# A change to a kernel

A Trainium2 kernel in raw Bass. Each change is traced through the code before it is run; then its result is given, and at the end why.

## The inputs

From the reference program:

~~~python
kernel_name = 'mk_decoder_preln_d2_seqx_r8_2e7b72'
~~~

The reference program's inputs, by name, type and shape:

~~~text
x: float32 [128, 64, 128]
ctx_1024: float32 [128, 64, 128]
mask_BxSxS2_ff0: float32 [128, 64, 64]
L0_attn_Wq: float32 [128, 1024]
L0_attn_Wkv: float32 [128, 128]
L0_attn_Wout: float32 [1024, 128]
L0_attn_bout: float32 [128]
L0_attn_rel_emb: float32 [32, 16]
L0_xattn_Wq: float32 [128, 128]
L0_xattn_bq: float32 [128]
L0_xattn_Wk: float32 [128, 128]
L0_xattn_bk: float32 [128]
L0_xattn_Wv: float32 [128, 128]
L0_xattn_bv: float32 [128]
L0_xattn_Wo: float32 [128, 128]
L0_xattn_bo: float32 [128]
L0_ffn_clip_x: float32 [1]
L0_ffn_clip_down: float32 [1]
L0_ffn_w_gate: float32 [352, 128]
L0_ffn_w_up: float32 [352, 128]
L0_ffn_w_down: float32 [128, 352]
L1_attn_norm1_w: float32 [128]
L1_attn_norm2_w: float32 [128]
L1_attn_g_wq: float32 [128, 128]
L1_attn_g_kv_down: float32 [128, 32]
L1_attn_g_k_up: float32 [32, 32]
L1_attn_g_v_up: float32 [32, 32]
L1_attn_g_wo: float32 [128, 128]
L1_attn_l_wq: float32 [128, 128]
L1_attn_l_wk: float32 [128, 32]
L1_attn_l_wv: float32 [128, 32]
L1_attn_l_wo: float32 [128, 128]
L1_xattn_Wq: float32 [128, 1024]
L1_xattn_bq: float32 [1024]
L1_xattn_Wk: float32 [128, 1024]
L1_xattn_bk: float32 [1024]
L1_xattn_Wv: float32 [128, 1024]
L1_xattn_bv: float32 [1024]
L1_xattn_Wo: float32 [1024, 128]
L1_xattn_bo: float32 [128]
L1_ffn_weight: float32 [128, 128]
L1_ffn_aux_weight1: float32 [128, 128]
L1_ffn_aux_weight2: float32 [128, 128]
L1_ffn_bias: float32 [128]
~~~

## The kernel

This version passes the check below. Parts that the changes do not touch are left out, as marked.

~~~python
from contextlib import ExitStack
import numpy as np
import concourse.bass as bass
from concourse import mybir
F32 = mybir.dt.float32
BF16 = mybir.dt.bfloat16
ALU = mybir.AluOpType
ACT = mybir.ActivationFunctionType
AX = mybir.AxisListType
P = 128
D = 128
S = 64
HEADS = 16
DH = 64
# ... lines 15 to 59 left out
CW = sum(w for _, _, w in CONSTS.values())
def after(eng, sem, t, back=0, per=1):
    if isinstance(t, int) and t - back < 0:
        return
    eng.wait_ge(sem, (t - back + 1) * per)
def gate(k, eng):
    eng.sem_inc(k["gates"], 1)
def landed(eng, sems, t, s, back=0):
    if isinstance(t, int) and t - back < 0:
        return
    eng.wait_ge(sems[s], (t - s - back) * 8 + 16)
def skewed(eng, n, pieces, unroll=2, whole_blocks=False):
    deepest = max(lag for lag, _ in pieces)
    start = min(-(-(deepest + 4) // unroll) * unroll, n)
    def step(u, parity):
        for lag, piece in pieces:
            t = u - lag
            if not isinstance(t, int) or 0 <= t < n:
                piece(t, (parity - lag) % unroll)
    for u in range(start):
        step(u, u % unroll)
    if start < n:
        if whole_blocks:
            eng.addr_align(256, max_nops=0)
        with eng.Fori(start // unroll, n // unroll) as i:
            for m in range(unroll):
                step(i * unroll + m, m)
    for u in range(n, n + deepest):
        step(u, u % unroll)
def tile_of(tensor, t):
    return tensor[:, t * D:(t + 1) * D] if isinstance(t, int) else tensor[:, bass.ds(t * D, D)]
# ... lines 91 to 128 left out
def load_late_weights(k, sp, loaded):
# ... lines 130 to 134 left out
    for to, frm in parts:
        sp.dma_start(to, frm, allow_slow_non_contiguous=True).then_inc(loaded, 16)
    sp.wait_ge(loaded, 16 * len(parts))
def setup(k, res, first):
# ... lines 139 to 141 left out
    k["X"] = sb("x", [P, k["NT"] * D])
    k["H"] = sb("h", [P, k["NT"] * D])
# ... lines 144 to 173 left out
    with ExitStack() as ctx:
# ... lines 175 to 202 left out
        def load(dst, src):
            loads.append((dst, src))
        load(k["constant"][:, :], dr["constants"])
        load(rel[:, :], dr["L0_attn_rel_emb"])
        load(k["a_wq"][:, :], dr["L0_attn_Wq"])
        for c in range(2):
            load(k["a_wkk"][:, c, :], dr["L0_attn_Wkv"][:, 0:DH])
        load(k["a_wv"][:, :], dr["L0_attn_Wkv"][:, DH:2 * DH])
        load(k["a_wo"][:, :, :], dr["L0_attn_Wout"].rearrange("(c p) n -> p c n", p=P))
        load(xwo[:, :, :], dr["L1_xattn_Wo"].rearrange("(c p) n -> p c n", p=P))
        load(k["l_bias"][:, :], dr["L1_ffn_bias"].rearrange("(p a) -> p a", a=1))
        for n, name in enumerate(("L0_attn_bout", "L0_xattn_bo", "L1_xattn_bo")):
            load(rows[0:1, n, :], dr[name].rearrange("(a n) -> a n", a=1))
        for name, dst in (("L0_xattn_Wq", "cwq"), ("L0_xattn_Wk", "cwk"), ("L0_xattn_Wv", "cwv"),
                          ("L0_xattn_Wo", "cwo"), ("L1_ffn_weight", "lw"),
                          ("L1_ffn_aux_weight1", "la1"), ("L1_ffn_aux_weight2", "la2")):
            load(sq[dst][:, :], dr[name])
        for name, dst in (("L0_xattn_bq", k["c_bq"]), ("L0_xattn_bk", k["c_bk"])):
            load(dst[:, :], dr[name].rearrange("(p a) -> p a", a=1))
        load(cbv[:, :], dr["L0_xattn_bv"].rearrange("(p a) -> p a", a=1))
        for n, name in enumerate(("L0_ffn_clip_x", "L0_ffn_clip_down")):
            load(k["f_clip"][:, n:n + 1], dr[name].rearrange("(a n) -> a n", a=1).to_broadcast([P, 1]))
        for n, name in enumerate(("L0_ffn_w_gate", "L0_ffn_w_up")):
            for c, (f0, fn) in enumerate(FCH):
                load(fw[0:fn, 3 * n + c, 0:D], dr[name][f0:f0 + fn, :])
        load(fw[:, 6, :], dr["L0_ffn_w_down"])
        for n, name in enumerate(("L1_attn_norm1_w", "L1_attn_norm2_w")):
            load(nw[:, n:n + 1], dr[name].rearrange("(p a) -> p a", a=1))
        load(raw_s[0][:, 0:D], dr["L1_attn_g_wq"])
        load(kvd[:, :], dr["L1_attn_g_kv_down"])
        load(kvup[:, 0:32], dr["L1_attn_g_k_up"])
        load(kvup[:, 32:64], dr["L1_attn_g_v_up"])
        load(raw_s[1][:, 0:D], dr["L1_attn_l_wq"])
        load(raw_s[1][:, D:D + 32], dr["L1_attn_l_wk"])
        load(raw_s[1][:, D + 32:D + 64], dr["L1_attn_l_wv"])
        for n, name in enumerate(("L1_attn_g_wo", "L1_attn_l_wo")):
            for pair in range(2):
                for q in range(4):
                    load(k["s_wo"][n][pair * 64 + q * 16:pair * 64 + q * 16 + 16, :],
                         dr[name][pair * 64:pair * 64 + 64, :].rearrange("(g r d) c -> r g d c", g=2, d=HD)[q])
        load(xbv[:, :], dr["L1_xattn_bv"].rearrange("(c p) -> p c", p=P))
        with nc.Block() as block:
            @block.sync
            def _(sp):
                sp.dma_start(*loads[0]).then_inc(first_loaded, 16)
                for to, frm in loads[2::2]:
                    sp.dma_start(to, frm, allow_slow_non_contiguous=True).then_inc(loaded, 16)
                for c0 in range(0, k["NT"], 8):
                    n = min(8, k["NT"] - c0)
                    sp.dma_start(k["X"][:, c0 * D:(c0 + n) * D].rearrange("p (t d) -> p t d", d=D),
                                 dr["x"].rearrange("(t p) d -> p t d", p=P)[:, c0:c0 + n, :]).then_inc(x_loaded, 16)
                sp.wait_ge(loaded, 16 * (len(loads) - 2))
                sp.wait_ge(x_loaded, 16 * -(-k["NT"] // 8))
# ... lines 256 to 370 left out
def new_norm(nc, ctx, prefix):
    sb, ps, sem = allocator(nc, ctx, prefix + "n")
    return {"stats": sb("stats", [P, 2, 6]), "mv": sb("mv", [P, 2, 2]), "ve": sb("ve", [P, 2]), "rstd": sb("rstd", [P, 2]),
            "xn": sb("xn", [P, 2, D]), "xT": sb("xT", [P, 2, P]),
            "stats_done": sem("stats"), "mv_done": sem("mean_var"), "ve_done": sem("var_eps"), "rstd_done": sem("rstd"),
            "xn_done": sem("normed"), "xT_psum": sem("xT_psum"), "xT_done": sem("xT")}
# ... lines 377 to 388 left out
def norm_apply(norm, dve, src, t, s):
    after(dve, norm["rstd_done"], t)
    after(dve, norm["xT_psum"], t, 2)
    dve.tensor_scalar(norm["xn"][:, s, :], src, norm["mv"][:, s, 0:1], norm["rstd"][:, s:s + 1],
                      ALU.subtract, ALU.mult).then_inc(norm["xn_done"], 1)
def wide_self_attention(k):
    nc, NT, X = k["nc"], k["NT"], k["X"]
    ident = const(k, "ident")
    scale = float(DH) ** -0.5
    with ExitStack() as ctx:
        sb, ps, sem = allocator(nc, ctx, "sa")
        norm = new_norm(nc, ctx, "sa")
        qT = sb("qT", [P, 2, 8, P])
        kT = sb("kT", [P, 2, P])
        vx = sb("vx", [P, 4, 2, DH])
# ... lines 404 to 407 left out
        pt = sb("pt", [P, 2, 2, 4, 2, S])
# ... lines 409 to 413 left out
        oo = [ps("oo0"), ps("oo1")]
        yy = ps("yy")
        q_psum, q_done, kv_psum, k_done, v_done = sem("q_psum"), sem("q"), sem("kv_psum"), sem("k"), sem("v")
        s_psum, biased, max_done, shifted = sem("scores_psum"), sem("scores"), sem("row_max"), sem("shifted")
        exp_done, sum_done, inv_done, prob_done = sem("exp"), sem("row_sum"), sem("inverse"), sem("probs")
        p_psum, p_done, o_psum, o_done = sem("probsT_psum"), sem("probsT"), sem("outT_psum"), sem("outT")
        y_psum, xb_done, x_done = sem("y_psum"), sem("x_plus_bias"), sem("x")
        with nc.Block() as block:
            @block.tensor
            def _(pe):
                def turn(t, four):
                    s = four % 2
                    after(pe, norm["xn_done"], t)
                    after(pe, k_done, t, 1)
                    after(pe, v_done, t, 1, per=3)
                    pe.transpose(misc[:, 0:P], norm["xn"][:, s, :], ident).then_inc(norm["xT_psum"], 1)
                def key_value(t, four):
                    s = four % 2
                    xT = norm["xT"]
                    after(pe, norm["xT_done"], t)
                    pe.matmul(misc[:, P:2 * P], k["a_wkk"][:, :, :].rearrange("p a b -> p (a b)"), xT[:, s, :], start=True, stop=True)
                    pe.matmul(misc[:, 2 * P:2 * P + DH], xT[:, s, :], k["a_wv"][:, :], start=True, stop=True).then_inc(kv_psum, 1)
                def queries(t, four):
# ... lines 437 to 444 left out
                def scores(t, four):
                    s = four % 2
                    after(pe, q_done, t, per=2)
                    after(pe, k_done, t)
# ... lines 449 to 453 left out
                                last = pe.matmul(qs[e][i, ch * S:(ch + 1) * S], qT[r, s, ch, i], kT[r, s, i], start=True, stop=True)
                    last.then_inc(s_psum, 1)
                def turn_probs(t, four):
                    s = four % 2
                    after(pe, prob_done, t)
                    for e in range(2):
                        after(pe, p_done, t, 1, per=2)
                        for m in range(4):
                            last = pe.transpose(pp[e][:, m * P:(m + 1) * P],
                                                sc[:, s, e, 2 * m:2 * m + 2, :].rearrange("p a b -> p (a b)"), ident)
                        last.then_inc(p_psum, 1)
                def attend(t, four):
                    s = four % 2
                    after(pe, v_done, t, per=3)
                    after(pe, p_done, t, per=2)
                    after(pe, o_done, t, 1, per=2)
                    gate(k, pe)
                    for b in range(2):
                        for u in range(2):
                            for e in range(2):
                                r = slice(u * 64, u * 64 + 64)
                                last = pe.matmul(oo[u][e * 64:e * 64 + 64, :].rearrange("p (m b i) -> p m b i", m=4, b=2)[:, :, b, :],
                                                 vx[r, four, (b + u) % 2, :], pt[r, s, e, :, b, :], start=True, stop=True)
                    last.then_inc(o_psum, 1)
                def output(t, four):
                    s = four % 2
                    after(pe, o_done, t, per=2)
                    after(pe, x_done, t, 1)
# ... lines 482 to 488 stand in the diff
                    s = four % 2
                    after(act, norm["xT_psum"], t)
                    after(act, q_psum, t, 2, per=2)
                    act.activation(norm["xT"][:, s, :], misc[:, 0:P], ACT.Copy).then_inc(norm["xT_done"], 1)
                def key_value(t, four):
                    s = four % 2
                    after(act, kv_psum, t)
                    after(act, s_psum, t, 2)
                    act.activation(kT[:, s, :], misc[:, P:2 * P], ACT.Copy).then_inc(k_done, 1)
                    after(act, o_psum, t, 4)
                    act.activation(vx[:, four, 0, :], misc[:, 2 * P:2 * P + DH], ACT.Copy).then_inc(v_done, 1)
                    for r in range(2):
                        act.activation(vx[r * 64:r * 64 + 64, four, 1, :], misc[64 - r * 64:128 - r * 64, 2 * P:2 * P + DH],
                                       ACT.Copy).then_inc(v_done, 1)
                def queries(t, four):
                    s = four % 2
                    after(act, s_psum, t, 2)
                    for b in range(2):
                        act.wait_ge(q_psum, t * 2 + b + 1)
                        act.activation(qT[:, s, 4 * b:4 * b + 4, :].rearrange("p c i -> p (c i)"), qs[b][:, :], ACT.Copy).then_inc(q_done, 1)
                def exponent(t, four):
                    s = four % 2
                    after(act, shifted, t)
                    act.activation(sc[:, s, :, :, :], sc[:, s, :, :, :], ACT.Exp).then_inc(exp_done, 1)
                def probsT(t, four):
                    s = four % 2
                    after(act, o_psum, t, 2)
                    for e in range(2):
                        act.wait_ge(p_psum, t * 2 + e + 1)
                        act.activation(pt[:, s, e, :, :, :].rearrange("p m b i -> p (m b i)"), pp[e][:, :], ACT.Copy).then_inc(p_done, 1)
                def outT(t, four):
                    s = four % 2
                    after(act, o_psum, t)
# ... lines 522 to 528 stand in the diff
                    norm_measure(k, norm, dve, tile_of(X, t), t, four % 2)
                def apply(t, four):
                    norm_apply(norm, dve, tile_of(X, t), t, four % 2)
                def softmax(t, four):
                    s = four % 2
                    after(dve, s_psum, t)
                    after(dve, p_psum, t, 2, per=2)
                    for e in range(2):
                        dve.scalar_tensor_tensor(out=sc[:, s, e, :, :], in0=qs[e][:, :].rearrange("p (c j) -> p c j", j=S), scalar=scale,
                                                 in1=k["a_bias"][:, e, :, :], op0=ALU.mult, op1=ALU.add).then_inc(biased, 1)
                    v = sc[:, s, :, :, :].rearrange("p e c j -> p (e c) j")
                    after(dve, biased, t, per=2)
                    dve.tensor_reduce(mx[:, s, :], v, AX.X, ALU.max).then_inc(max_done, 1)
                    after(dve, max_done, t)
                    dve.tensor_tensor(v, v, bcast(mx[:, s, :], 2, S), ALU.subtract).then_inc(shifted, 1)
                def sums(t, four):
                    s = four % 2
                    after(dve, exp_done, t)
                    dve.tensor_reduce(sm[:, s, :], sc[:, s, :, :, :].rearrange("p e c j -> p (e c) j"), AX.X, ALU.add).then_inc(sum_done, 1)
                    after(dve, sum_done, t)
                    after(dve, prob_done, t, 2)
                    dve.reciprocal(rs[:, s, :], sm[:, s, :]).then_inc(inv_done, 1)
                def residual(t, four):
                    s = four % 2
                    after(dve, y_psum, t)
                    after(dve, xb_done, t)
                    dve.tensor_tensor(tile_of(X, t), yy[:, 0:D], xb[:, s, :], ALU.add).then_inc(x_done, 1)
                def copy_x(t, four):
                    s = four % 2
                    after(dve, x_done, t, 2)
                    dve.tensor_tensor(xb[:, s, :], tile_of(X, t), k["a_row"][:, :], ALU.add).then_inc(xb_done, 1)
                skewed(dve, NT, [(5, residual), (0, measure), (2, softmax), (0, apply), (4, copy_x), (2, sums)], 4)
            @block.gpsimd
            def _(pool):
# ... lines 563 to 569 left out
                skewed(pool, NT, [(0, rsqrt), (2, normalise)], 4)
def wide_cross_attention(k):
    nc, NT, X = k["nc"], k["NT"], k["X"]
    ident = const(k, "ident")
    scale = float(DH) ** -0.5
    with ExitStack() as ctx:
        sb, ps, sem = allocator(nc, ctx, "xa")
        norm = new_norm(nc, ctx, "xa")
        last = new_norm(nc, ctx, "la")
        th = sb("th", [P, 2, P])
        out = sb("out", [P, 2, D])
        product_psum, tanh_done, back_psum, out_done = sem("product_psum"), sem("tanh"), sem("back_psum"), sem("out")
        stored = [sem(f"stored{s}") for s in range(2)]
        cT = sb("cT", [P, 2, P])
        qT = sb("qT", [P, 2, 8, P])
        kT = sb("kT", [P, 2, 8, P])
        vx = sb("vx", [P, 4, 2, 4, 2, DH])
        sc = sb("sc", [P, 2, 2, 8, S])
        mx = sb("mx", [P, 2, 16])
        sm = sb("sm", [P, 2, 16])
        rs = sb("rs", [P, 2, 16])
        pt = sb("pt", [P, 2, 2, 4, 2, S])
        oT = sb("oT", [P, 2, 2, 4, P])
        xb = sb("xb", [P, 2, D])
        misc = ps("misc")
        qs = [ps("qs0"), ps("qs1")]
        pp = [ps("pp0"), ps("pp1")]
        oo = [ps("oo0"), ps("oo1")]
        yy = ps("yy")
        ctx_in = [sem(f"ctx_in{s}") for s in range(2)]
        q_psum, q_done, k_psum, k_done, v_psum, v_done = sem("q_psum"), sem("q"), sem("k_psum"), sem("k"), sem("v_psum"), sem("v")
        s_psum, max_done, shifted = sem("scores_psum"), sem("row_max"), sem("shifted")
        exp_done, sum_done, inv_done, prob_done = sem("exp"), sem("row_sum"), sem("inverse"), sem("probs")
        p_psum, p_done, o_psum, o_done = sem("probsT_psum"), sem("probsT"), sem("outT_psum"), sem("outT")
        y_psum, xb_done, x_done = sem("y_psum"), sem("x_plus_bias"), sem("x")
        with nc.Block() as block:
            @block.sync
            def _(sp):
                def load(t, s):
                    after(sp, k_psum, t, 2, per=2)
                    after(sp, v_psum, t, 2, per=2)
                    at = slice(t * P, (t + 1) * P) if isinstance(t, int) else bass.ds(t * P, P)
                    sp.dma_start(cT[:, s, :], k["ctxT"][at, :]).then_inc(ctx_in[s], 16)
                def store(t, s):
                    after(sp, out_done, t)
# ... lines 615 to 621 stand in the diff
            def _(pe):
                def turn(t, four):
                    s = four % 2
# ... lines 625 to 661 stand in the diff
                    for b in range(2):
                        after(pe, shifted, t, 1, per=2)
                        for c in range(4):
                            ch = 4 * b + c
                            final = pe.matmul(qs[b][:, c * P:(c + 1) * P], k["x_wq"][:, ch * P:(ch + 1) * P],
                                             norm["xT"][:, s, :], start=True, stop=True)
                        final.then_inc(q_psum, 1)
                def keys(t, four):
# ... lines 670 to 676 stand in the diff
                                             cT[:, s, :], start=True, stop=True)
                        final.then_inc(k_psum, 1)
                def scores(t, four):
                    s = four % 2
                    after(pe, q_done, t, per=2)
                    after(pe, k_done, t, per=2)
                    gate(k, pe)
                    for ch in range(8):
                        for e in range(2):
                            for b in range(2):
                                r, i = slice(e * 64, e * 64 + 64), slice(b * 64, b * 64 + 64)
                                final = pe.matmul(qs[e][i, ch * S:(ch + 1) * S], qT[r, s, ch, i], kT[r, s, ch, i], start=True, stop=True)
                    final.then_inc(s_psum, 1)
# ... lines 690 to 696 stand in the diff
                                                sc[:, s, e, 2 * m:2 * m + 2, :].rearrange("p a b -> p (a b)"), ident)
                        final.then_inc(p_psum, 1)
# ... lines 699 to 705 stand in the diff
                            for u in range(2):
# ... lines 707 to 737 stand in the diff
                    after(act, product_psum, t)
                    after(act, back_psum, t, 2)
# ... lines 740 to 748 stand in the diff
                    act.activation(sc[:, s, :, :, :], sc[:, s, :, :, :], ACT.Exp, scale=scale).then_inc(exp_done, 1)
                def probsT(t, four):
                    s = four % 2
                    after(act, o_psum, t, 2)
                    for e in range(2):
                        act.wait_ge(p_psum, t * 2 + e + 1)
                        act.activation(pt[:, s, e, :, :, :].rearrange("p m b i -> p (m b i)"), pp[e][:, :], ACT.Copy).then_inc(p_done, 1)
                def outT(t, four):
                    s = four % 2
                    after(act, o_psum, t)
# ... lines 759 to 765 stand in the diff
                    norm_measure(k, norm, dve, tile_of(X, t), t, four % 2)
                def apply(t, four):
                    norm_apply(norm, dve, tile_of(X, t), t, four % 2)
                def queries(t, four):
                    s = four % 2
                    after(dve, s_psum, t, 2)
                    for b in range(2):
                        dve.wait_ge(q_psum, t * 2 + b + 1)
                        dve.tensor_tensor(qT[:, s, 4 * b:4 * b + 4, :], qs[b][:, :].rearrange("p (c i) -> p c i", c=4),
                                          bcast(k["x_bq"][:, 4 * b:4 * b + 4], 2, P), ALU.add).then_inc(q_done, 1)
                def keys(t, four):
                    s = four % 2
                    after(dve, s_psum, t, 2)
                    for b in range(2):
                        dve.wait_ge(k_psum, t * 2 + b + 1)
                        dve.tensor_tensor(kT[:, s, 4 * b:4 * b + 4, :], pp[b][:, :].rearrange("p (c i) -> p c i", c=4),
                                          bcast(k["x_bk"][:, 4 * b:4 * b + 4], 2, P), ALU.add).then_inc(k_done, 1)
                def softmax(t, four):
                    s = four % 2
                    after(dve, s_psum, t)
                    for e in range(2):
                        dve.tensor_reduce(mx[:, s, 8 * e:8 * e + 8], qs[e][:, :].rearrange("p (c j) -> p c j", j=S),
                                          AX.X, ALU.max).then_inc(max_done, 1)
                    after(dve, p_psum, t, 2, per=2)
                    for e in range(2):
                        dve.wait_ge(max_done, t * 2 + e + 1)
                        dve.tensor_tensor(sc[:, s, e, :, :], qs[e][:, :].rearrange("p (c j) -> p c j", j=S),
                                          bcast(mx[:, s, 8 * e:8 * e + 8], 2, S), ALU.subtract).then_inc(shifted, 1)
                def sums(t, four):
                    s = four % 2
                    after(dve, exp_done, t)
                    dve.tensor_reduce(sm[:, s, :], sc[:, s, :, :, :].rearrange("p e c j -> p (e c) j"), AX.X, ALU.add).then_inc(sum_done, 1)
                    after(dve, sum_done, t)
                    after(dve, prob_done, t, 2)
                    dve.reciprocal(rs[:, s, :], sm[:, s, :]).then_inc(inv_done, 1)
# ... lines 801 to 807 stand in the diff
                    s = four % 2
                    after(dve, x_done, t, 2)
                    dve.tensor_tensor(xb[:, s, :], tile_of(X, t), k["x_row"][:, :], ALU.add).then_inc(xb_done, 1)
                def measure_last(t, four):
                    after(dve, x_done, t)
                    gate(k, dve)
                    norm_measure(k, last, dve, tile_of(X, t), t, four % 2)
                def apply_last(t, four):
                    norm_apply(last, dve, tile_of(X, t), t, four % 2)
                def finish(t, four):
                    s = four % 2
# ... lines 819 to 826 stand in the diff
                    norm_rsqrt(k, norm, pool, t, four % 2)
                def normalise(t, four):
                    s = four % 2
                    after(pool, inv_done, t)
                    v = sc[:, s, :, :, :].rearrange("p e c j -> p (e c) j")
                    pool.tensor_tensor(v, v, bcast(rs[:, s, :], 2, S), ALU.mult).then_inc(prob_done, 1)
                def rsqrt_last(t, four):
                    norm_rsqrt(k, last, pool, t, four % 2)
                skewed(pool, NT, [(0, rsqrt), (5, rsqrt_last), (2, normalise)], 4)
def narrow_cross_attention(k):
    nc, NT, X = k["nc"], k["NT"], k["X"]
    ident = const(k, "ident")
    quarter = const(k, "head_of_quarter")
    scale = float(HD) ** -0.5
    with ExitStack() as ctx:
        sb, ps, sem = allocator(nc, ctx, "ca")
        norm = new_norm(nc, ctx, "ca")
        cx = sb("cx", [P, 2, D])
        xcT = sb("xcT", [P, 2, 2 * P])
        mask = sb("mask", [P, 2, S])
        qT = sb("qT", [P, 2, P])
        kT = sb("kT", [P, 2, P])
        kz = sb("kz", [P, 2, 4, P])
        vz = sb("vz", [P, 4, 2, 4, 64])
        vo = sb("vo", [P, 2, 32])
        sc = sb("sc", [P, 4, HEADS, S])
        mx = sb("mx", [P, 2, HEADS])
        pt = sb("pt", [P, 2, 8, P])
# ... lines 855 to 866 left out
        xT_psum, xT_done, qkv_psum, q_done, k_done, kz_done = (sem("xcT_psum"), sem("xcT"), sem("qkv_psum"), sem("q"),
                                                               sem("k"), sem("k_blocks"))
        v_done, s_psum, biased, max_done, shifted = (sem("v"), sem("scores_psum"), sem("scores"), sem("row_max"), sem("shifted"))
        exp_done, p_psum, p_done, a_psum, inv_done, o_done = (sem("exp"), sem("probsT_psum"), sem("probsT"),
                                                              sem("outT_psum"), sem("inverse"), sem("outT"))
        y_psum, xb_done, x_done, off_done = sem("y_psum"), sem("x_plus_bias"), sem("x"), sem("offset")
        with nc.Block() as block:
            @block.sync
            def _(sp):
                def load(t, s):
                    at = slice(t * P, (t + 1) * P) if isinstance(t, int) else bass.ds(t * P, P)
                    after(sp, xT_psum, t, 2)
                    sp.dma_start(cx[:, s, :], k["dram"]["ctx_1024"][at, :]).then_inc(ctx_in[s], 16)
                    after(sp, biased, t, 2, per=2)
                    sp.dma_start(mask[:, s, :], k["dram"]["mask"][at, :]).then_inc(mask_in[s], 16)
                def keep(t, s):
                    at = slice(t * P, (t + 1) * P) if isinstance(t, int) else bass.ds(t * P, P)
                    after(sp, xT_done, t)
                    sp.dma_start(k["ctxT"][at, :], xcT[:, s, P:2 * P]).then_inc(kept[s], 16)
                skewed(sp, NT, [(2, keep), (0, load)])
                for s in range(2):
                    sp.wait_ge(kept[s], 16 * len(range(s, NT, 2)))
            @block.tensor
            def _(pe):
                def turn(t, four):
# ... lines 892 to 894 left out
                    after(pe, xT_done, t, 1)
                    after(pe, x_done, t, 7)
                    pe.transpose(m1[:, 0:P], norm["xn"][:, s, :], ident).then_inc(norm["xT_psum"], 1)
                    pe.transpose(m1[:, P:2 * P], cx[:, s, :], ident).then_inc(xT_psum, 1)
                def project(t, four):
                    s = four % 2
                    after(pe, xT_done, t)
                    after(pe, q_done, t, 1)
                    after(pe, k_done, t, 1)
                    after(pe, v_done, t, 1, per=4)
# ... lines 905 to 907 left out
                def scores(t, four):
# ... lines 909 to 919 left out
                def attend(t, four):
                    s = four % 2
                    after(pe, v_done, t, per=4)
                    after(pe, p_done, t, per=2)
                    after(pe, o_done, t, 1)
                    pe.wait_ge(biased, min(t + 4, NT) * 2 if isinstance(t, int) else (t + 4) * 2)
                    gate(k, pe)
                    for b in range(2):
                        for q in range(2):
                            for c in range(4):
                                i = slice(b * 64, b * 64 + 64)
                                pe.matmul(num[c * 32:c * 32 + 32, i], vz[:, four, b, c, q * 16:q * 16 + 32], pt[:, s, 2 * c + q, i],
                                          start=(q == 0), stop=(q == 1))
                    for q in range(2):
                        for c in range(4):
                            last = pe.matmul(den[c * 32:c * 32 + 32, :], vo[:, q, :], pt[:, s, 2 * c + q, :],
                                             start=(q == 0), stop=(q == 1))
                    last.then_inc(a_psum, 1)
                def turn_probs(t, four):
                    after(pe, exp_done, t)
                    for b in range(2):
                        after(pe, p_done, t, 1, per=2)
# ... lines 942 to 946 left out
                def output(t, four):
                    s = four % 2
                    after(pe, o_done, t)
                    after(pe, x_done, t, 1)
                    pe.wait_ge(xT_done, min(t + 7, NT) if isinstance(t, int) else t + 7)
# ... lines 952 to 954 left out
                skewed(pe, NT, [(3, scores), (2, project), (1, turn), (6, attend), (5, turn_probs), (7, output)], 4)
            @block.scalar
            def _(act):
                def turned(t, four):
                    s = four % 2
                    after(act, xT_psum, t)
                    after(act, qkv_psum, t, 2)
                    landed(act, kept, t, s, 2)
                    act.activation(xcT[:, s, :], m1[:, 0:2 * P], ACT.Copy).then_inc(xT_done, 1)
                def queries_keys(t, four):
# ... lines 965 to 967 left out
                    act.activation(kT[:, s, :], m2[:, P:2 * P], ACT.Identity, bias=k["c_bk"][:, 0:1]).then_inc(k_done, 1)
                    after(act, s_psum, t, 2)
                    act.activation(qT[:, s, :], m2[:, 0:P], ACT.Identity, bias=k["c_bq"][:, 0:1], scale=scale).then_inc(q_done, 1)
                def values(t, four):
                    after(act, a_psum, t, 4)
                    for r in range(2):
                        for b in range(2):
                            act.activation(vz[r * 64:r * 64 + 64, four, b, :, :].rearrange("p c (q w) -> p (c q) w", q=2)[:, :, r * HD:r * HD + HD],
                                           m2[b * 64:b * 64 + 64, 2 * P:3 * P].rearrange("p (n e d) -> p n e d", e=2, d=HD)[:, :, r, :],
                                           ACT.Copy).then_inc(v_done, 1)
                def exponent(t, four):
                    after(act, shifted, t)
                    act.activation(sc[:, four, :, :], sc[:, four, :, :], ACT.Exp).then_inc(exp_done, 1)
                def probsT(t, four):
                    s = four % 2
                    after(act, a_psum, t, 2)
                    for b in range(2):
                        act.wait_ge(p_psum, t * 2 + b + 1)
                        act.activation(pt[:, s, 4 * b:4 * b + 4, :].rearrange("p a b -> p (a b)"), pp[b][:, :], ACT.Copy).then_inc(p_done, 1)
                def apply(t, four):
                    s = four % 2
                    after(act, off_done, t)
                    after(act, norm["xT_psum"], t, 2)
# ... lines 991 to 994 left out
                skewed(act, NT, [(2, queries_keys), (1, turned), (2, values), (4, exponent), (5, probsT), (0, apply)], 4)
            @block.vector
            def _(dve):
                def measure(t, four):
# ... lines 999 to 1005 left out
                def softmax(t, four):
# ... lines 1007 to 1024 left out
                def residual(t, four):
# ... lines 1026 to 1028 left out
                    dve.tensor_tensor(tile_of(X, t), m1[:, 2 * P:3 * P], xb[:, s, :], ALU.add).then_inc(x_done, 1)
# ... lines 1030 to 1036 left out
                skewed(dve, NT, [(8, residual), (0, measure), (3, softmax), (6, normalise), (0, offset)], 4)
            @block.gpsimd
            def _(pool):
# ... lines 1040 to 1045 left out
                def blocks(t, four):
                    s = four % 2
                    after(pool, k_done, t)
                    after(pool, s_psum, t, 2)
                    pool.tensor_tensor(kz[:, s, :, :], bcast(kT[:, s, :], 1, 4), bcast(quarter, 2, P), ALU.mult).then_inc(kz_done, 1)
                def copy_x(t, four):
                    after(pool, x_done, t, 2)
                    pool.tensor_tensor(xb[:, four % 2, :], tile_of(X, t), k["c_row"][:, :], ALU.add).then_inc(xb_done, 1)
                skewed(pool, NT, [(4, shift), (0, rsqrt), (2, blocks), (6, copy_x)], 4)
def ffn(k):
    nc, NT, X, H = k["nc"], k["NT"], k["X"], k["H"]
    ident = const(k, "ident")
    NG = NT // GROUP
    GW = GROUP * P
    with ExitStack() as ctx:
        sb, ps, sem = allocator(nc, ctx, "ff")
        HT = sb("hidden", [P, 3, NT * P])
# ... lines 1063 to 1089 left out
        with nc.Block() as block:
            @block.scalar
            def _(act):
                act.activation(sig[:, :], k["f_clip"][:, :], ACT.Exp, scale=-1.0).then_inc(e_done, 1)
                act.activation(identb[:, :], ident, ACT.Copy)
                def apply(g, s):
# ... lines 1096 to 1099 left out
                skewed(act, NG, [(2, apply)], 4)
            @block.vector
            def _(dve):
# ... lines 1103 to 1116 left out
                def largest(g, s):
                    after(dve, normed, g, per=GROUP)
                    cols = slice(g * GW, (g + 1) * GW) if isinstance(g, int) else bass.ds(g * GW, GW)
                    to = xmax[:, g:g + 1] if isinstance(g, int) else xmax[:, bass.ds(g, 1)]
                    dve.tensor_reduce(to, H[:, cols], AX.X, ALU.max, apply_absolute_value=True).then_inc(top_done, 1)
                skewed(dve, NG, [(2, offsets), (0, statistics), (4, largest), (0, mean_variance)], 4)
# ... lines 1123 to 1130 left out
            def _(pool):
# ... lines 1132 to 1138 left out
                skewed(pool, NG, [(0, rsqrt)], 4)
                pool.wait_ge(top_done, NG + 1)
                pool.partition_all_reduce(alltop[:, 0:1], top[:, 0:1], P, bass.bass_isa.ReduceOp.max).then_inc(all_done, 1)
        with ExitStack() as c2:
# ... lines 1143 to 1150 left out
            r1, r2, q_done, t_psum, t_done = sem2("rounded"), sem2("clipped"), sem2("quantised"), sem2("xT_psum"), sem2("xT")
            g_psum, u_psum, s_done, h_done = sem2("gate_psum"), sem2("up_psum"), sem2("silu"), sem2("hidden")
            top2, all2 = sem2("top"), sem2("all_top")
            def group_of(tensor, g):
                return tensor[:, g * GW:(g + 1) * GW] if isinstance(g, int) else tensor[:, bass.ds(g * GW, GW)]
            with nc.Block() as block:
                @block.vector
                def _(dve):
# ... lines 1159 to 1162 left out
                    def hidden(c):
                        f0, fn = FCH[c]
                        def piece(g, s):
                            dve.wait_ge(u_psum, g * 3 + c + 1)
                            dve.wait_ge(s_done, g * 3 + c + 1)
                            cols = slice(g * GW, (g + 1) * GW) if isinstance(g, int) else bass.ds(g * GW, GW)
# ... lines 1169 to 1171 left out
                    def largest(g, s):
                        cols = slice(g * GW, (g + 1) * GW) if isinstance(g, int) else bass.ds(g * GW, GW)
                        at = slice(g, g + 1) if isinstance(g, int) else bass.ds(g, 1)
# ... lines 1175 to 1177 left out
                    skewed(dve, NG, [(5, hidden(0)), (2, integers), (5, hidden(1)), (5, hidden(2)), (6, largest)], 4)
# ... lines 1179 to 1184 left out
                def _(pool):
# ... lines 1186 to 1189 left out
                    skewed(pool, NG, [(1, clipped)], 4)
# ... lines 1191 to 1193 left out
                def _(pe):
                    def turn(g, s):
# ... lines 1196 to 1207 left out
                    skewed(pe, NG, [(3, turn), (4, products)], 4)
                @block.scalar
                def _(act):
                    def scaled(g, s):
                        after(act, q_done, g, 4)
                        act.activation(xr[:, s, :], group_of(H, g), ACT.Copy, bias=MAGIC, scale=sinv[:, 0:1]).then_inc(r1, 1)
                    def turned(g, s):
                        after(act, t_psum, g)
                        after(act, u_psum, g, 2, per=3)
                        act.activation(xqT[:, s % 2, :], tp[s % 2][:, 0:GW], ACT.Copy).then_inc(t_done, 1)
# ... lines 1218 to 1222 left out
                    skewed(act, NG, [(3, turned), (0, scaled), (4, silu)], 4)
        with ExitStack() as c3:
# ... lines 1225 to 1229 left out
            r1, r2, q_done, y_psum, scaled, x_done = sem3("clip_high"), sem3("rounded"), sem3("quantised"), sem3("y_psum"), sem3("scaled"), sem3("x")
            with nc.Block() as block:
                @block.vector
                def _(dve):
                    def clip_high(g, s):
                        cols = slice(g * GW, (g + 1) * GW) if isinstance(g, int) else bass.ds(g * GW, GW)
# ... lines 1236 to 1247 left out
                    def residual_x(g, s):
                        after(dve, scaled, g)
                        dve.tensor_tensor(group_of(X, g), group_of(X, g), yt[:, s, :], ALU.add).then_inc(x_done, 1)
                    skewed(dve, NG, [(0, clip_high), (3, scale_down), (0, clip_low), (3, residual_x)])
                @block.scalar
                def _(act):
                    def integers(g, s):
                        after(act, r2, g, per=3)
                        after(act, y_psum, g, 2)
                        for c, (f0, fn) in enumerate(FCH):
                            act.activation(hq[0:fn, s, c, :], hr[0:fn, s, c, :], ACT.Copy, bias=-MAGIC).then_inc(q_done, 1)
                    skewed(act, NG, [(1, integers)])
                @block.tensor
                def _(pe):
# ... lines 1262 to 1269 left out
                    skewed(pe, NG, [(2, down)])
def narrow_self_attention(k, local):
    nc, NT, X, H = k["nc"], k["NT"], k["X"], k["H"]
# ... lines 1273 to 1279 left out
    with ExitStack() as ctx:
# ... lines 1281 to 1302 left out
        names = ("stats", "mean_var", "var_eps", "rms_var_eps", "rstd", "hidden", "rms_stats", "rms_mean_var", "mean_square", "rms_ve",
                 "rms", "normed", "hT_psum", "hT", "qkv_psum", "cos", "sin", "rotated", "squared", "qk_ms", "qk_mse", "qk_r",
                 "qkn", "v", "qkT_psum", "qT", "k_blocks", "scores_psum", "exp", "av_psum", "inverse", "out",
                 "outT_psum", "outT", "y_psum", "hsum", "x", "zeroed", "masked", "ones")
        sg = {n: sem(n) for n in names}
        late_loaded = sem("late_weights")
        with nc.Block() as block:
            if not local:
                @block.sync
                def _(sp):
                    load_late_weights(k, sp, late_loaded)
            @block.tensor
            def _(pe):
                def turn(t, four):
# ... lines 1317 to 1335 left out
                def scores(t, four):
# ... lines 1337 to 1346 left out
                def attend(t, four):
# ... lines 1348 to 1361 left out
                def output(t, four):
                    s = four % 2
                    after(pe, sg["outT"], t)
# ... lines 1365 to 1367 left out
                skewed(pe, NT, [(4, turn_queries_keys), (6, turn_out), (2, project), (5, attend), (6, output), (1, turn), (4, scores)], 4)
            @block.scalar
            def _(act):
                def turned(t, four):
# ... lines 1372 to 1374 left out
                    act.activation(hT[:, s, :], misc[:, 0:P], ACT.Copy).then_inc(sg["hT"], 1)
                def values(t, four):
# ... lines 1377 to 1379 left out
                    for b in range(2):
                        for e in range(2):
                            act.activation(vz[e * 64:e * 64 + 64, four, :, b, e, 0:HD],
                                           qkv[b * 64:b * 64 + 64, D + 32:D + 64].rearrange("p (n e d) -> p n e d", n=2, e=2)[:, :, e, :],
                                           ACT.Copy).then_inc(sg["v"], 1)
                def queriesT(t, four):
# ... lines 1386 to 1388 left out
                    act.activation(qT[0:32, s, :, :, :].rearrange("p b r i -> p r b i"),
                                   tq[0:32, :].rearrange("p (r b i) -> p r b i", r=4, b=2), ACT.Copy).then_inc(sg["qT"], 1)
                def key_blocks(t, four):
# ... lines 1392 to 1394 left out
                    for g in range(KVG):
                        act.activation(kz[0:32, s, :, g, :], tk[0:32, 0:P].rearrange("p (b j) -> p b j", b=2), ACT.Copy,
                                       scale=groups[0:32, g:g + 1]).then_inc(sg["k_blocks"], 1)
                def exponent(t, four):
# ... lines 1399 to 1404 left out
                def outT(t, four):
                    s = four % 2
                    after(act, sg["outT_psum"], t)
                    act.activation(oT[:, s, :], yy[:, 0:P], ACT.Copy).then_inc(sg["outT"], 1)
                act.wait_ge(sg["ones"], 2)
                skewed(act, NT, [(4, queriesT), (6, outT), (4, key_blocks), (2, values), (1, turned), (4, exponent)], 4)
            @block.vector
            def _(dve):
# ... lines 1413 to 1507 left out
                def residual(t, four):
# ... lines 1509 to 1529 left out
                if local:
                    skewed(dve, NT, [(4, qk_apply), (7, residual), (0, rms_measure), (1, rms_apply), (7, residual_x), (0, rms_mean),
                                     (2, rotate), (0, rms_square), (2, rotate_sum), (0, rms_epsilon), (2, qk_measure),
                                     (5, invert_sums), (2, qk_sum), (5, divide), (2, qk_epsilon)], 4)
                else:
                    skewed(dve, NT, [(4, qk_apply), (7, residual), (0, hidden), (1, normed_hidden), (1, hidden_itself),
# ... lines 1536 to 1538 left out
            def _(pool):
# ... lines 1540 to 1556 left out
                skewed(pool, NT, [(0, rms_rsqrt if local else rsqrt), (2, qk_rsqrt)], 4)
def build(nc, dram, tiles):
    k = {"nc": nc, "dram": dram, "NT": tiles}
# ... lines 1560 to 1592 left out
~~~

## The check

Each version is built for the chip and then run in the instruction-level simulator with its race detector on. The run must end, and the outputs must be finite and agree with the reference within bounds. A version can fail by a data race, a semaphore race, a deadlock, NaN or inf, wrong values, a read of memory that it has not written, or a refusal by the build. The simulator fills memory that was never written with NaN and refuses most reads of bytes that still belong to an earlier tile. The race detector takes semaphore waits and drains, with what follows from them, as order. Queue order serves between TensorE's matmuls and transposes, except in the row-tile case below; on another engine it does not order a compute instruction's write after an earlier compute instruction's read, whatever the distance. It also counts as data races, when nothing orders them, two engines on one PSUM bank and 32-partition quadrant, reads included; two matmuls from different row tiles of one tiling mode into one bank and quadrant; and two Pool instructions in which different Q7 cores both read or both write the same 16 partitions, the cores being counted from each operand's start partition. A wait on an engine's compute instruction covers its earlier compute instructions. Most reads of SBUF or PSUM bytes last written under another tensor's name are refused, padding included.

## Change 1, to the kernel above

~~~diff
--- before.py
+++ after.py
@@ -482,7 +482,7 @@
                     for n in range(8):
                         last = pe.matmul(yy[:, 0:D], oT[:, s, n % 2, n // 2, :], k["a_wo"][:, n, :], start=(n == 0), stop=(n == 7))
                     last.then_inc(y_psum, 1)
-                skewed(pe, NT, [(4, attend), (2, scores), (1, turn), (3, turn_probs), (1, key_value), (1, queries), (4, output)], 4)
+                skewed(pe, NT, [(2, scores), (4, attend), (1, key_value), (1, queries), (3, turn_probs), (4, output), (0, turn)], 4)
             @block.scalar
             def _(act):
                 def turned(t, four):
@@ -522,7 +522,7 @@
                     after(act, y_psum, t, 2)
                     for u in range(2):
                         act.activation(oT[:, s, u, :, :].rearrange("p m i -> p (m i)"), oo[u][:, :], ACT.Copy).then_inc(o_done, 1)
-                skewed(act, NT, [(1, turned), (4, outT), (1, key_value), (1, queries), (2, exponent), (3, probsT)], 4)
+                skewed(act, NT, [(4, outT), (1, key_value), (1, queries), (2, exponent), (3, probsT), (0, turned)], 4)
             @block.vector
             def _(dve):
                 def measure(t, four):
@@ -615,7 +615,7 @@
                     to = k["dram"]["out"]
                     to = to[t * P:(t + 1) * P, :] if isinstance(t, int) else to[bass.ds(t * P, P), :]
                     sp.dma_start(to, out[:, s, :]).then_inc(stored[s], 16)
-                skewed(sp, NT, [(0, load), (10, store)])
+                skewed(sp, NT, [(0, load), (8, store)])
                 for s in range(2):
                     sp.wait_ge(stored[s], 16 * len(range(s, NT, 2)))
             @block.tensor
@@ -625,37 +625,36 @@
                     after(pe, norm["xn_done"], t)
                     after(pe, norm["xT_done"], t, 1)
                     after(pe, last["xT_done"], t, 6)
-                    after(pe, tanh_done, t, 7)
+                    after(pe, tanh_done, t, 6)
                     pe.transpose(misc[:, 0:P], norm["xn"][:, s, :], ident).then_inc(norm["xT_psum"], 1)
                 def turn_last(t, four):
                     s = four % 2
                     after(pe, last["xn_done"], t)
                     after(pe, last["xT_done"], t, 1)
-                    after(pe, tanh_done, t, 2)
+                    after(pe, tanh_done, t, 1)
+                    pe.wait_ge(norm["xT_done"], min(t + 5, NT) if isinstance(t, int) else t + 5)
                     pe.transpose(misc[:, 2 * P:3 * P], last["xn"][:, s, :], ident).then_inc(last["xT_psum"], 1)
                 def product(t, four):
                     s = four % 2
                     after(pe, last["xT_done"], t)
                     after(pe, tanh_done, t, 1)
+                    pe.wait_ge(norm["xT_done"], min(t + 6, NT) if isinstance(t, int) else t + 6)
                     pe.matmul(misc[:, 3 * P:4 * P], k["l_w"][:, :], last["xT"][:, s, :], start=True, stop=True).then_inc(product_psum, 1)
                 def turn_back(t, four):
                     s = four % 2
                     after(pe, tanh_done, t)
                     after(pe, out_done, t, 1)
-                    pe.wait_ge(x_done, min(t + 5, NT) if isinstance(t, int) else t + 5)
+                    pe.wait_ge(x_done, min(t + 2, NT) if isinstance(t, int) else t + 2)
                     pe.transpose(yy[:, 2 * P:3 * P], th[:, s, :], ident).then_inc(back_psum, 1)
                 def values(t, four):
                     s = four % 2
                     landed(pe, ctx_in, t, s)
                     after(pe, o_done, t, 3, per=2)
-                    after(pe, v_done, t, 1, per=2)
+                    after(pe, v_done, t, 1, per=4)
                     wv = k["x_wv"][:, :].rearrange("p (m u c) -> p m u c", m=4, u=2)
-                    for order in range(2):
-                        for r in range(2):
-                            b = (r + order) % 2
-                            final = pe.matmul(oo[order][r * 64:r * 64 + 64, :].rearrange("p (m c) -> p m c", m=4),
-                                             cT[:, s, b * 64:b * 64 + 64], wv[:, :, r, :], start=True, stop=True)
-                        final.then_inc(v_psum, 1)
+                    for u in range(2):
+                        pe.matmul(oo[u][:, :].rearrange("p (m c) -> p m c", m=4), cT[:, s, :], wv[:, :, u, :],
+                                  start=True, stop=True).then_inc(v_psum, 1)
                 def queries(t, four):
                     s = four % 2
                     after(pe, norm["xT_done"], t)
@@ -670,7 +669,7 @@
                     s = four % 2
                     landed(pe, ctx_in, t, s)
                     for b in range(2):
-                        after(pe, p_done, t, 2, per=2)
+                        after(pe, p_done, t, 3, per=2)
                         for c in range(4):
                             ch = 4 * b + c
                             final = pe.matmul(pp[b][:, c * P:(c + 1) * P], k["x_wk"][:, ch * P:(ch + 1) * P],
@@ -690,7 +689,7 @@
                 def turn_probs(t, four):
                     s = four % 2
                     after(pe, prob_done, t)
-                    pe.wait_ge(k_done, 2 * (min(t + 2, NT) if isinstance(t, int) else t + 2))
+                    pe.wait_ge(k_done, 2 * (min(t + 3, NT) if isinstance(t, int) else t + 3))
                     for e in range(2):
                         for m in range(4):
                             final = pe.transpose(pp[e][:, m * P:(m + 1) * P],
@@ -699,7 +698,7 @@
                 def attend(t, four):
                     s = four % 2
                     after(pe, p_done, t, per=2)
-                    pe.wait_ge(v_done, 2 * (min(t + 3, NT) if isinstance(t, int) else t + 3))
+                    pe.wait_ge(v_done, 4 * (min(t + 3, NT) if isinstance(t, int) else t + 3))
                     gate(k, pe)
                     for m in range(4):
                         for b in range(2):
@@ -707,31 +706,30 @@
                                 for e in range(2):
                                     r = slice(u * 64, u * 64 + 64)
                                     final = pe.matmul(oo[u][e * 64:e * 64 + 64, (2 * m + b) * S:(2 * m + b + 1) * S],
-                                                     vx[r, four, (b + u) % 2, m, e, :], pt[r, s, e, m, b, :], start=True, stop=True)
+                                                     vx[r, four, b, m, e, :], pt[r, s, e, m, b, :], start=True, stop=True)
                     final.then_inc(o_psum, 1)
                 def output(t, four):
                     s = four % 2
                     after(pe, o_done, t, per=2)
                     after(pe, x_done, t, 1)
-                    after(pe, out_done, t, 6)
+                    after(pe, out_done, t, 3)
                     for n in range(8):
                         final = pe.matmul(yy[:, 0:D], oT[:, s, n % 2, n // 2, :], k["x_wo"][:, n, :], start=(n == 0), stop=(n == 7))
                     final.then_inc(y_psum, 1)
-                skewed(pe, NT, [(2, scores), (1, turn), (6, turn_last), (7, product), (3, turn_probs), (1, values), (1, queries), (3, attend),
-                                (1, keys), (3, output), (8, turn_back)], 4, whole_blocks=True)
+                skewed(pe, NT, [(2, scores), (4, attend), (6, product), (1, keys), (1, values), (1, queries), (3, turn_probs), (4, output),
+                                (6, turn_back), (5, turn_last), (0, turn)], 4, whole_blocks=True)
             @block.scalar
             def _(act):
                 def turned(t, four):
                     s = four % 2
                     after(act, norm["xT_psum"], t)
-                    after(act, last["xT_psum"], t, 5)
-                    after(act, product_psum, t, 6)
                     after(act, q_psum, t, 2, per=2)
                     act.activation(norm["xT"][:, s, :], misc[:, 0:P], ACT.Copy).then_inc(norm["xT_done"], 1)
                 def turned_last(t, four):
                     s = four % 2
                     after(act, last["xT_psum"], t)
-                    after(act, product_psum, t, 1)
+                    act.wait_ge(norm["xT_psum"], min(t + 6, NT) if isinstance(t, int) else t + 6)
+                    after(act, product_psum, t, 2)
                     act.activation(last["xT"][:, s, :], misc[:, 2 * P:3 * P], ACT.Copy).then_inc(last["xT_done"], 1)
                 def tanh(t, four):
                     s = four % 2
@@ -740,9 +738,11 @@
                     act.activation(th[:, s, :], misc[:, 3 * P:4 * P], ACT.Tanh, bias=k["l_bias"][:, 0:1]).then_inc(tanh_done, 1)
                 def values(t, four):
                     after(act, o_psum, t, 4)
-                    for order in range(2):
-                        act.wait_ge(v_psum, t * 2 + order + 1)
-                        act.activation(vx[:, four, order, :, :, :].rearrange("p m e d -> p (m e d)"), oo[order][:, :], ACT.Copy).then_inc(v_done, 1)
+                    for u in range(2):
+                        act.wait_ge(v_psum, t * 2 + u + 1)
+                        for b in range(2):
+                            act.activation(vx[u * 64:u * 64 + 64, four, b, :, :, :].rearrange("p m e d -> p (m e d)"),
+                                           oo[u][b * 64:b * 64 + 64, :], ACT.Copy).then_inc(v_done, 1)
                 def exponent(t, four):
                     s = four % 2
                     after(act, shifted, t, per=2)
@@ -759,7 +759,7 @@
                     after(act, y_psum, t, 2)
                     for u in range(2):
                         act.activation(oT[:, s, u, :, :].rearrange("p m i -> p (m i)"), oo[u][:, :], ACT.Copy).then_inc(o_done, 1)
-                skewed(act, NT, [(1, turned), (6, turned_last), (7, tanh), (3, probsT), (1, values), (2, exponent), (3, outT)], 4)
+                skewed(act, NT, [(4, outT), (6, tanh), (2, exponent), (1, values), (3, probsT), (0, turned), (5, turned_last)], 4)
             @block.vector
             def _(dve):
                 def measure(t, four):
@@ -801,7 +801,7 @@
                 def residual(t, four):
                     s = four % 2
                     after(dve, y_psum, t)
-                    after(dve, back_psum, t, 5)
+                    after(dve, back_psum, t, 2)
                     after(dve, xb_done, t)
                     dve.tensor_tensor(tile_of(X, t), yy[:, 0:D], xb[:, s, :], ALU.add).then_inc(x_done, 1)
                 def copy_x(t, four):
@@ -819,8 +819,8 @@
                     after(dve, back_psum, t)
                     landed(dve, stored, t, s, 2)
                     dve.tensor_tensor(out[:, s, :], yy[:, 2 * P:3 * P], tile_of(X, t), ALU.add).then_inc(out_done, 1)
-                skewed(dve, NT, [(4, residual), (9, finish), (2, softmax), (0, measure), (5, measure_last), (3, copy_x), (2, sums),
-                                 (1, queries), (0, apply), (5, apply_last), (1, keys)], 4)
+                skewed(dve, NT, [(5, residual), (7, finish), (2, softmax), (0, measure), (5, measure_last), (1, keys), (2, sums),
+                                 (1, queries), (0, apply), (5, apply_last), (4, copy_x)], 4)
             @block.gpsimd
             def _(pool):
                 def rsqrt(t, four):
~~~

### Trace

1. Hunks in order.
 - Self attention PE list: `turn` goes from lag 1 to 0 and to the end; attend and scores swap. Touches `misc`, `oo`, `qs`.
 - Self attention ACT list: `turned` goes to lag 0, last; `outT` goes first.
 - Cross SP: store lag 10 to 8.
 - Cross PE waits in turn, turn_last, product and turn_back (`misc`, `yy`).
 - Cross PE `values`: two full 128-row matmuls into `oo[u]`, `v_done` per 4.
 - keys (`p_done` back 3), turn_probs (`k_done` t+3), attend (`v_done` 4*(t+3), index `b`), output (`out_done` back 3), new PE order.
 - Cross ACT: turned loses two waits, turned_last gains one, values makes four copies into `vx`, new order.
 - Cross DVE: residual waits `back_psum` back 2, new lags and order.

2. Self `misc`. Does turn(u) overwrite what ACT still reads? PE step u ends with turn(u), which waits k_done(u-1) and v_done(u-1) per=3; ACT serves these in step u before turned(u). At u=1: k_done>=1, v_done>=3. The next write of that bank is key_value(u), which waits xT_done(u), so turned(u) has finished reading. At u=0 both waits are skipped and the bank is untouched. `xT[s]` is rewritten after q_psum(t-2). Closed.

3. Self cycle check, step u. attend(u-4) needs p_done(u-4), ACT step u-1. outT(u-4) needs o_psum(u-4), second on PE. turn_probs(u-3) needs the pool's normalise(u-3), step u-1. output(u-4) needs o_done(u-4) and x_done(u-5), the first DVE piece of step u. turn(u) needs DVE apply(u), which stands after softmax(u-2), whose s_psum PE gives first. The inner lines of PE queries are left out; in the printed list queries(u-1) still follows scores(u-2). No cycle. In the tail, output(t) waits o_done(t) before attend(t+1), so `oo` is also safe there.

4. Cross `misc` has three users: transpose at 0:P, last at 2P:3P, product at 3P:4P. PE order in step u is product(u-6), turn_last(u-5), turn(u).
 - product(u-6): last xT_done(u-6), tanh_done(u-7), and norm xT_done >= u, meaning turned(u-1). No ACT reader is left.
 - turn_last(u-5): tanh_done(u-6), last xT_done(u-6), norm xT_done >= u.
 - turn(u): xT_done(u-1), last xT_done(u-6), tanh_done(u-6).

5. Do the waits removed from `turned` leave a collision? turned(u) waits xT_psum(u), and the Trainium skill (TensorE page) states that matmuls complete in program order, so turn_last(u-5) is finished as well. turned_last(u-5) waits xT_psum >= u+1, so turn(u) is not still writing. Head: u=5 gives turn_last(0) with xT_done>=5, turned_last(0) with xT_psum>=6 (turn(5) is last in that PE step), and product(0) in step 6 with xT_done>=6. Tail: `min(...,NT)`. In the loop t+6 with lag 5 is at most NT. `last["xT"]` slot reuse: product_psum(t-2), its only reader. Closed.

6. `yy`. output(u-4) waits x_done(u-5) and out_done(u-7); turn_back(u-6) waits out_done(u-7) and x_done >= u-4, meaning residual(u-5). DVE residual(u-4) in step u+1 waits back_psum(u-6), so it does not read during turn_back(u-6). finish(u-6) follows it, and output(u-3) waits out_done(u-6). Trips: step 6, turn_back(0) needs x_done>=2, residual(1), whose y_psum came in step 5. Step 7: residual(2) waits back_psum(0), finish(0), then output(3) passes out_done(0). Tail: turn_back(NT-2) needs x_done=NT at u=NT+4, where residual(NT-1) needs back_psum(NT-3) from NT+3. No cycle.

7. `oo`. attend(u-4) needs v_done >= 4*(u-1), so values up to u-2 have been copied out; outT(u-5) is covered by output(u-5), which waited o_done(u-5) in step u-1. values(u-1) waits o_done(u-4): outT(u-4) heads ACT step u and needs only attend, already issued, and y_psum(u-6). Tail without values: output still waits. Row tiles: attend sends row half u only into `oo[u]`, and the full-array matmul in that bank comes after o_done.

8. Values contents. `wv[:, :, u, :]` is [128,4,128] and the output is [128,4,128], 512 fp32, one bank. Row b*64+j of `oo[u]` is token j of batch half b with the weights of half u. Copies put it in `vx[u*64.., four, b]`, 512 columns from (m e d), c = (e d). The old slot (b+u)%2 held, for rows u, batch ((b+u)%2+u)%2 = b, so reading index `b` gives the same data. All eight (u,b) areas are written under `vx` before v_done reaches 4(t+1). The ACT copies shift 64 partitions, as self attention's `vx` copies do from `misc`; starts are 0 or 64. Slot reuse: o_psum(t-4) is attend of the same slot, PE step u-1.

9. `pp`. keys(u-1) waits p_done(u-4), the latest probsT; DVE's keys(u-2) reads are covered by scores(u-2), which waits k_done(u-2) per 2 first in the step. turn_probs(u-3) waits k_done >= 2u, meaning DVE keys(u-1), which stands ahead of sums and needs k_psum(u-1) issued earlier. Tail: attend(u-4) waits p_done(u-4) before turn_probs(u-3).

10. `qs`. scores(u-2) still precedes queries(u-1), which waits shifted(u-2) per 2. DVE softmax waits s_psum(u-2) and p_psum(u-4), both issued.

11. Cross cycle check over ACT and DVE. tanh(u-6) needs product(u-6), which needs turned_last(u-6) of step u-1, which needs turn(u-1), the end of PE step u-1, which needs apply(u-1). exponent(u-2) then frees sums(u-2), queries(u-1) and apply(u). apply_last(u-5) needs pool rsqrt_last(u-5), fed by measure_last(u-5) earlier in the same DVE step. Every edge points back.

12. SP and rest. finish(u-7) waits for store(u-9), SP step u-1; store(u-8) needs finish(u-8), DVE step u-1. load waits v_psum per=2, and values still increments twice. copy_x at lag 4 waits x_done(u-6); residual(u-5) takes xb_done from step u-1. finish reads X after measure_last already waited x_done. `th` reuse: back_psum(t-2). The body of norm_measure is left out; on DVE, measure, measure_last, apply and apply_last stay in order.

13. No fault is found on any printed line. The riskiest new access is ACT reading `misc` in turned and turned_last beside three PE writers; it closes by `act.wait_ge(norm["xT_psum"], min(t + 6, NT)...)` and the two new `norm["xT_done"]` waits on PE. What remains is the left-out lines. The forecast is a pass.

Verdict before the run: it passes the check (chance of passing: 88 in 100).

### Result

The version passed the check. It also gave the right result on a Trainium2 chip.

## Why change 1 passed

A near version failed with a data race:

~~~text
PsumBankConflict: PSUM bank conflict (core 0): PE WRITE(xa_oo0) and the earlier Activation READ(xa_oo0) both use PSUM bank 5, partitions 0-31, and nothing orders them: the earlier instruction is Activation instruction #3360 and engine PE is only synchronized with Activation instructions through #3359.
Prior Instruction I-13507 : ACT Activation wait:S[xa_v_psum]>=1 out=[dt.float32@xa_vx_set:[[4096, 64], [1, 512]]] in=[dt.float32@xa_oo0_set:[[512, 64], [1, 512]], 0, 1, 0] func=ActivationFunctionType.Copy  update:S[xa_v]++1
[cut]
~~~

From that version to this one:

~~~diff
--- before.py
+++ after.py
@@ -651,4 +651,5 @@
                     landed(pe, ctx_in, t, s)
                     after(pe, o_done, t, 3, per=2)
+                    after(pe, v_done, t, 1, per=4)
                     wv = k["x_wv"][:, :].rearrange("p (m u c) -> p m u c", m=4, u=2)
                     for u in range(2):
~~~

The easiest place to break is the reuse of `oo` by the cross attention's `values` on the first trips. Each tile now writes `oo[0]` and `oo[1]`, and ACT empties them in four copies, each adding 1 to `v_done`. The line `after(pe, v_done, t, 1, per=4)` makes values(1) wait for 4 and values(2) for 8, so all copies of the tile before have finished.

No other printed wait does this there. `after(pe, o_done, t, 3, per=2)` is skipped for t below 3. `attend` waits `4 * (min(t + 3, NT)...)`, but its first trip is step 4, where it asks for 12; values(1) and values(2) run in steps 2 and 3. From step 4 on, that wait ahead of `values` already covers the previous tile's copies.

The near version lacks exactly this line. Its message names a PE write of `xa_oo0` against an ACT read that waits `S[xa_v_psum]>=1` and adds to `xa_v`: the first copy of values(0). The PE writer is not printed; it is likely values(1). PE was synchronised with ACT only through #3359, one instruction short of #3360.

The rule comes from the message and the stated check: two engines on one PSUM bank and quadrant need an order, reads included. The Trainium skill's PSUM page describes the same collision on hardware.

The trace in hindsight. One count is false: step 8 says "All eight (u,b) areas", but a tile has four, two values of u by two of b, which is why `v_done` is counted per 4. Its conclusion stands. Step 7 decided the `oo` question but left a gap: "attend(u-4) needs v_done >= 4*(u-1), so values up to u-2 have been copied out" holds only from u=4. For values(1) and values(2) there is no `attend` yet, and the `o_done` wait is skipped. The trace never quotes `after(pe, v_done, t, 1, per=4)`, which closes those two trips, and step 13 ranks `misc` as riskiest instead.

Step 3 rested partly on the left-out lines of self attention's `queries`, and step 12 on the left-out body of `norm_measure`; the pass settles both for this check. The separate chip run gave the right result.

To carry over. When a reordered software pipeline reuses a PSUM bank, check the head trips by hand: a later stage's wait that covers the steady state may not have run yet, and a lagged wait such as `o_done` back 3 is skipped, so a wait that covers the previous tile's copies must already have run there, such as a direct one with the right count per tile.
